# A change to a kernel

A Trainium2 kernel in Tile. Each change is traced through the code before it is run; then its result is given, and at the end why.

## The kernel

This version passes the check below. Parts that the changes do not touch are left out, as marked.

~~~python
from contextlib import ExitStack
import concourse.bass as bass
import concourse.tile as tile
from concourse import mybir
from concourse.masks import make_identity
from concourse._compat import with_exitstack
F32 = mybir.dt.float32
BF = mybir.dt.bfloat16
F16 = mybir.dt.float16
F8 = mybir.dt.float8e4
I32 = mybir.dt.int32
I8 = mybir.dt.int8
# ... lines 13 to 19 left out
P = 128
# ... lines 21 to 45 left out
):
    nc = tc.nc
    N, D = x.shape
    H, _, O = gat_w1.shape
    F = w1.shape[1]
    NT = N // P
    DC = D // P
    FC = F // P
    NB = 512
    NNB = N // NB
# ... lines 56 to 59 left out
    VW = 3 * O
# ... lines 61 to 74 left out
    KR = 2 * H + 1
# ... lines 76 to 87 left out
    with tc.tile_pool(name="ps_x", bufs=4, space=PSUM) as ps_x:
        for q in range(NT // 4):
# ... lines 90 to 93 left out
            for c in range(DC):
                pt = ps_x.tile([P, NB], F32, name="pt")
# ... lines 96 to 105 left out
    def to_rows(dst, cols, k, ps_pool):
        for q in range(NT // 8):
            pr = ps_pool.tile([KR, 8, P], BF, name="pr", tag="turn")
# ... lines 109 to 129 left out
    def row_peaks(peak, t, v, score, ps_pool, pool):
        part = pool.tile([P, H, NNB], F32, name="part")
        for w in range(NNB):
            cols = slice(w * NB, (w + 1) * NB)
# ... lines 134 to 141 left out
    def shift_rows(peak, tops, ps_pool, pool):
        cols = pool.tile([P, NT, KR], BF, name="shift_cols")
# ... lines 144 to 171 left out
    def gat_layer(src_t, dst_t, w, a, first):
        with ExitStack() as layer:
            prep = layer.enter_context(tc.tile_pool(name="prep", bufs=1))
# ... lines 175 to 197 left out
            terms = prep.tile([P, NT, 2 * H], F32, name="terms")
            steep = prep.tile([P, NT, H], F32, name="steep")
            mean = prep.tile([P, DC], F32, name="mean")
            with ExitStack() as scope:
                rows = scope.enter_context(tc.tile_pool(name="rows", bufs=3))
                work = scope.enter_context(tc.tile_pool(name="peak_work", bufs=2))
                once = scope.enter_context(tc.tile_pool(name="peak_once", bufs=1))
                ps_t = scope.enter_context(tc.tile_pool(name="ps_t", bufs=2, space=PSUM))
# ... lines 206 to 231 left out
                for t in range(NT):
                    v = load_rows(rows, t, first)
                    if first:
                        if t % 2 == 0:
                            stage = work.tile([P, NT, 2 * P], BF, name="stage")
                        for q in range(NT // 8):
                            pt = ps_t.tile([P, 8, P], BF, name="pv", tag="turn")
# ... lines 239 to 258 left out
            work = layer.enter_context(tc.tile_pool(name="gat_work", bufs=2))
# ... lines 260 to 262 left out
            ps_m = layer.enter_context(tc.tile_pool(name="ps_m", bufs=2, space=PSUM))
            v_sb = new_values(vals, "v_sb")
            for t in range(NT):
                pv = ps_m.tile([P, NB], F32, name="misc")
# ... lines 267 to 288 left out
            for nb in range(NNB):
                cols = slice(nb * NB, (nb + 1) * NB)
# ... lines 291 to 295 left out
                for c in range(DC):
                    num = tail.tile([P, NB], F32, name="num")
                    den = tail.tile([P, NB], F32, name="den")
                    for hp in range(c * HC // 2, (c + 1) * HC // 2):
                        slope = work.tile([P, 2, NB], F32, name="slope")
                        for j in range(2):
                            h = 2 * hp + j
                            pr = ps_m.tile([P, NB], F32, name="misc")
# ... lines 304 to 375 left out
                    nc.vector.scalar_tensor_tensor(
                        half, num, 0.0, half, op0=ALU.max, op1=ALU.add
                    )
                    nc.vector.tensor_tensor(
                        dst_t[:, c, cols], half, src_t[:, c, cols], op=ALU.add
# ... lines 381 to 412 left out
    def layer_norm(xs, gamma, beta, ps_pool):
# ... lines 414 to 427 left out
        for c in range(DC):
            nc.vector.tensor_tensor(cen[:, c, :], cen[:, c, :], dev, op=ALU.mult)
            nc.vector.tensor_scalar(
# ... lines 431 to 435 left out
                op1=ALU.add,
# ... lines 437 to 441 left out
    ) as ps_q:
        wq_sb = qkv_w.tile([P, DC, 3 * D], F32, name="wq_sb")
        nc.sync.dma_start(wq_sb, w_qkv.rearrange("(c p) e -> p c e", p=P))
        for nb in range(NNB):
            cols = slice(nb * NB, (nb + 1) * NB)
            nc.sync.dma_start(x_spill[nb], feat_a[:, :, cols])
            hn = layer_norm(feat_a[:, :, cols], g1_sb, be1_sb, ps_q)
            for s, to in ((0, q_t), (1, k_t)):
                for c in range(DC):
# ... lines 451 to 459 left out
                    if s == 0:
                        nc.scalar.mul(to[:, c, cols], pq, SCALE)
                    else:
                        nc.vector.tensor_copy(to[:, c, cols], pq)
            for t in range(TB):
                pv = ps_q.tile([P, NB], F32, name="misc")
                for k in range(DC):
                    nc.tensor.matmul(
                        pv[:, :D],
# ... lines 469 to 473 left out
                put_values(v_sb, nb * TB + t, pv[:, :D])
    def head(t, h):
        return t[h % HC * O : (h % HC + 1) * O, h // HC, :]
    with ExitStack() as scope:
        rows = scope.enter_context(tc.tile_pool(name="t_rows", bufs=3))
        work = scope.enter_context(tc.tile_pool(name="t_peak_work", bufs=2))
        once = scope.enter_context(tc.tile_pool(name="t_peak_once", bufs=1))
        ps_p = scope.enter_context(tc.tile_pool(name="t_ps_p", bufs=3, space=PSUM))
        ps_t = scope.enter_context(tc.tile_pool(name="t_ps_t", bufs=2, space=PSUM))
        peak = once.tile([P, NT, H], F32, name="t_peak")
        for t in range(NT):
            v = load_rows(rows, t, False)
            to_bias(v, ALU.is_equal)
            def add_qk(ps, h, cols):
                nc.tensor.matmul(
                    ps,
                    head(q_t, h)[:, t * P : (t + 1) * P],
                    head(k_t, h)[:, cols],
# ... lines 492 to 495 left out
        top = once.tile([P, NT, H], F32, name="t_top")
# ... lines 497 to 499 left out
    work = ctx.enter_context(tc.tile_pool(name="t_work", bufs=2))
# ... lines 501 to 503 left out
    ps_m = ctx.enter_context(tc.tile_pool(name="t_ps_m", bufs=2, space=PSUM))
    for nb in range(NNB):
        cols = slice(nb * NB, (nb + 1) * NB)
# ... lines 507 to 510 left out
        for c in range(DC):
            den = ln.tile([P, NB], F32, name="t_den", tag="dev")
            for hp in range(c * HC // 2, (c + 1) * HC // 2):
                av = ps_a.tile([P, NB], F32, name="av")
                for mt in range(NT):
                    ps = ps_s.tile([P, 2, NB], F32, name="ps")
                    for j in range(2):
                        nc.tensor.matmul(
                            ps[:, j, :],
                            select[:, 2 * hp + j, :],
                            shift[:, cols],
# ... lines 522 to 532 left out
                    for j in range(2):
                        h = 2 * hp + j
                        nc.tensor.matmul(
                            ps[:, j, :],
                            head(k_t, h)[:, mt * P : (mt + 1) * P],
                            head(q_t, h)[:, cols],
# ... lines 539 to 547 left out
        for c in range(DC):
# ... lines 549 to 557 left out
            nc.vector.scalar_tensor_tensor(
                res[:, c, :], res[:, c, :], bp_sb[:, c : c + 1], pp, op0=ALU.add, op1=ALU.add
            )
        hn = layer_norm(res, g2_sb, be2_sb, ps_m)
        HB = NB // 2
# ... lines 563 to 606 left out
class Checks:
# ... lines 608 to 612 left out
    def column(self, rows=P):
        self.n += 1
        return self.ok[:rows, self.n - 1 : self.n]
    def below(self, pool, values, bound):
        top = pool.tile([P, 1], F32, name="check_top", tag="check_top")
        self.nc.vector.tensor_reduce(
            top, values, AX.XY if len(values.shape) == 3 else AX.X, ALU.max,
# ... lines 620 to 622 left out
    def above(self, pool, values, bound):
        low = pool.tile([values.shape[0], 1], F32, name="check_low", tag="check_low")
        self.nc.vector.tensor_reduce(low, values, AX.X, ALU.min)
        self.nc.vector.tensor_scalar(
            self.column(values.shape[0]), low, bound, None, op0=ALU.is_ge
# ... lines 628 to 630 left out
TILES = ((8, 8, 8, 8), (8, 8, 8, 8))
def block_starts(tiles):
    return [sum(tiles[:i]) for i in range(len(tiles))]
class Rows:
    def __init__(self, nc, blocks, tiles):
        self.nc, self.blocks, self.tiles = nc, blocks, tiles
    def load(self, to, at, cols=slice(None)):
        end = at + to.shape[1]
        for block, start, n in zip(self.blocks, block_starts(self.tiles), self.tiles):
            a, b = max(at, start), min(end, start + n)
            if a < b:
                self.nc.sync.dma_start(
                    to[:, a - at : b - at, :],
                    block[(a - start) * P : (b - start) * P, cols].rearrange(
                        "(t p) d -> p t d", p=P
                    ),
                )
@with_exitstack
def graph_attention(
# ... lines 650 to 652 left out
    rows,
# ... lines 654 to 657 left out
    rows_p,
    ident_f,
    handed,
):
    nc = tc.nc
    N = adj.shape[0]
    H, D, O = weights[0][0].shape
    DC = D // P
    NT = N // P
    NL = len(weights)
    STARTS = [block_starts(tiles) for tiles in TILES]
    BT = max(max(tiles) for tiles in TILES)
    W = BT * P
    HB = 512
    NW = W // HB
    G = 4
    PER = HB // P
    NG = NT // G
    V1 = O + 1
    VW = 2 * V1
    dram = ctx.enter_context(tc.tile_pool(name="g_dram", bufs=1, space=DRAM))
    s_d = [dram.tile([H, N], F32, name=f"s_d{l}") for l in range(NL)]
    keep = ctx.enter_context(tc.tile_pool(name="g_keep", bufs=1))
    some = ctx.enter_context(tc.tile_pool(name="g_some", bufs=2))
# ... lines 682 to 684 left out
    ep = ctx.enter_context(tc.tile_pool(name="g_ep", bufs=1))
# ... lines 686 to 690 left out
    vst = [keep.tile([P, G, H, 2 * VW], F16, name=f"vst{q}") for q in range(NG)]
    def turn_bank(shape, dtype):
        return ps.tile(shape, dtype, name="turn", tag="turn", bufs=2)
    spare = []
    def spare_bank():
        spare.append(0)
        return ps.tile([P, 512], F32, name=f"bank{(len(spare) - 1) % 6}")
# ... lines 698 to 702 left out
    pt = turn_bank([P, HB], F32)
    nc.tensor.matmul(pt[:, 0:2], once, tiny, start=True, stop=True)
    nc.vector.tensor_scalar(checks.column(), pt[:, 0:1], 2.0**-20, None, op0=ALU.is_equal)
    bits = keep.tile([P, P], F16, name="g_bits")
    seen = keep.tile([P, 3], F32, name="g_seen")
    for at, pattern in ((0, 0x38), (32, 0x8000), (64, 0x3880), (96, 0x80)):
        nc.vector.memset(bits[at : at + 32].bitcast(U16), pattern)
    pt = turn_bank([P, P], F16)
    nc.tensor.transpose(pt, bits, ident_h)
    for k, pattern in enumerate((0x38, 0x8000, 0x3880)):
        nc.vector.tensor_scalar(
            seen[:, k : k + 1], pt[:, 32 * k : 32 * k + 1].bitcast(U16), float(pattern), None,
# ... lines 715 to 719 left out
    def mask_load(nb, c, i, r=None):
        if r is None:
            r = rows_p.tile([P, 2, G * P], I32, name="g_adj", bufs=3)
        at = STARTS[0][nb] * P + i * 2 * P
        nc.sync.dma_start(
            r,
            adj[at : at + 2 * P, c * G * P : (c + 1) * G * P].rearrange("(k r) m -> k r m", r=2),
        )
        loaded[nb, c, i] = r
    def mask_clip(nb, c, i, load=True):
        v = rows_p.tile([P, G * P, 2], F8, name="adj_8", bufs=5)
        nc.vector.tensor_scalar(
            v.rearrange("p m r -> p r m"),
            loaded.pop((nb, c, i)),
            1.0,
            -(2.0**-30),
            op0=ALU.min,
            op1=ALU.max,
            saturate=False,
        )
# ... lines 740 to 746 stand in the diff
            if nb == 0:
                masks.setdefault((0, 0), []).append(built[nb, c])
        v = clipped.pop((nb, c, i))
# ... lines 750 to 755 stand in the diff
            w = STARTS[0][nb] // PER + i // 2
# ... lines 757 to 762 stand in the diff
        for i in range(NW):
            nc.sync.dma_start(
                b[:, i].rearrange("p g n -> p (g n)").bitcast(U8), mask_d[first + i][c]
            )
        masks.setdefault((l, nb), []).append(b)
    class Layer:
        pass
    layers = []
    coming_rows = {}
    def weights_load(l):
        w, a = weights[l]
        L = Layer()
        L.a_sb = ep.tile([P, H, 2, O], F32, name="e_terms")
        nc.sync.dma_start(
            L.a_sb.rearrange("p h s o -> p (h s o)"), spread(a, [[0, P], [1, H * 2 * O]])
        )
        L.w_ext = keep.tile([P, DC, D + 2 * H], F32, name="g_w_ext")
        for c in range(DC):
            nc.sync.dma_start(
                L.w_ext[:, c, 0:D].rearrange("p (h o) -> p h o", o=O),
                w[:, c * P : (c + 1) * P, :].rearrange("h p o -> p h o"),
            )
        L.terms = keep.tile([P, 2, NT, H], F32, name=f"g_terms{l}")
        L.negd = L.terms[:, 1]
        L.r = keep.tile([P, NT, H], F32, name=f"g_r{l}")
        L.tops = keep.tile([P, NT], F32, name=f"g_tops{l}")
        L.ft = {}
        layers.append(L)
    def weights_steps(l):
        L = layers[l]
        values_ = L.w_ext[:, :, 0:D]
        terms = L.w_ext[:, :, D:].rearrange("p c (k h) -> p c k h", k=2)
        held = {}
        def step_times(k):
            wa = some.tile([P, H, 2, V1], F32, name="g_prod").rearrange("p h i v -> p (h i v)")
            held[k] = wa[:, : DC * D].rearrange("p (c h o) -> p c h o", c=DC, o=O)
            nc.vector.tensor_tensor(
                held[k],
                values_.rearrange("p c (h o) -> p c h o", o=O),
                L.a_sb[:, :, k, :].unsqueeze(1).to_broadcast([P, DC, H, O]),
                op=ALU.mult,
            )
        def step_sums(k):
            nc.vector.tensor_reduce(terms[:, :, k, :], held.pop(k), AX.X, ALU.add)
        def step_ends():
            nc.vector.tensor_scalar(terms[:, :, 1, :], terms[:, :, 1, :], -1.0, None, op0=ALU.mult)
            nc.vector.tensor_scalar(values_, values_, UP, None, op0=ALU.mult)
        steps = []
# ... lines 811 to 839 stand in the diff
                    L.ft[q][:, c, t * P : (t + 1) * P],
                    L.w_ext[:, c, :],
# ... lines 842 to 854 stand in the diff
            if l == 0 and q != 1:
                if t == 0:
                    held["prods"] = ep.tile([P, G, H, 2, V1], F32, name="ev_broad")
                prod = held[t] = held["prods"][:, t]
            else:
                prod = held[t] = some.tile([P, H, 2, V1], F32, name="g_prod")
            by_head = big.rearrange("p i h -> p h i").unsqueeze(3)
            nc.vector.tensor_tensor(
                prod[:, :, :, :O],
                pv[:, :D].rearrange("p (h o) -> p h o", o=O).unsqueeze(2).to_broadcast([P, H, 2, O]),
                by_head.to_broadcast([P, H, 2, O]),
                op=ALU.mult,
            )
            nc.vector.tensor_scalar(prod[:, :, :, O:], by_head, UP, None, op0=ALU.mult)
        def split(t):
            part = held.pop(t).rearrange("p h i v -> p h (i v)")
            halves = vst[q][:, t].rearrange("p h (k v) -> p h k v", k=2)
            if first or t % 2 == 1:
                nc.scalar.copy(halves[:, :, 0, :], part)
# ... lines 874 to 895 stand in the diff
            (L.tops, VALUE_MAX * UP),
            (L.negd, DST_MAX),
            (L.r.rearrange("p t h -> p (t h)"), R_MAX),
        ):
            checks.below(some, values_, bound)
    later = []
    def take(n):
        return [step for _ in range(min(n, len(later))) for step in later.pop(0)]
    def s_fetch(l, nb, p):
        s_b = s_p.tile([P, 2, W], F32, name="s_b")
        first, n = STARTS[l][nb] * P, TILES[l][nb] * P
        for j in range(2):
            row = s_d[l][2 * p + j : 2 * p + j + 1, first : first + n]
            nc.sync.dma_start(s_b[:, j, :n], spread(row, [[0, P], [1, n]]))
        return s_b
    def apart(i):
        l, nb, p, g = groups[i]
        return l > 0 and i < len(groups) - NG and g in ((6,), (1, 6))[p % 2]
    def compare(i):
        l, nb, p, g = groups[i]
        L, s_b = layers[l], s_of[l, nb, p]
        t8 = s8[i] = t_p.tile([P, 2, NW, G, HB], F8, name="t8")
        more = (7, 11, 15, 23, 27, 31) if l == 0 else (3, 7, 11, 15, 19, 23, 27)
        if apart(i):
            u8[i] = [rows_p.tile([P, NW, G, HB], F8, name="g_adj", bufs=3) for j in range(2)]
        def step(k):
            mt = g * G + k
            for j in range(2):
                to = t8[:, j, :, k, :]
                s = s_b[:, j, :].rearrange("p (w n) -> p w n", n=HB)
                negd = L.negd[:, mt, 2 * p + j : 2 * p + j + 1]
                if (j == 1 or mt in more) and not (i == 0 and k == 0):
                    nc.scalar.activation(to.bitcast(I8), s, AF.Sign, bias=negd, scale=-1.0)
                else:
                    nc.vector.tensor_scalar(
                        to, s, negd, -1.0, op0=ALU.is_ge, op1=ALU.mult, saturate=False
                    )
        def mask():
            both = t8.rearrange("p j w g n -> p j (w g n)").bitcast(I32)
            m32 = masks[l, nb][g].rearrange("p w g n -> p (w g n)").bitcast(I32)
            for j, u in enumerate(u8.get(i, ())):
                nc.vector.scalar_tensor_tensor(
                    u.rearrange("p w g n -> p (w g n)").bitcast(I32),
                    t8[:, j].rearrange("p w g n -> p (w g n)").bitcast(I32),
                    -1, m32, op0=ALU.bitwise_xor, op1=ALU.bitwise_and,
                )
            nc.vector.scalar_tensor_tensor(
                both, m32.unsqueeze(1).to_broadcast(list(both.shape)), SIGNS, both,
                op0=ALU.bitwise_or, op1=ALU.bitwise_and,
            )
        return [lambda k=k: step(k) for k in range(G)] + [mask]
    def pair_end(l, nb, p, ev):
        L = layers[l]
        n = TILES[l][nb]
        first = STARTS[l][nb]
# ... lines 951 to 956 stand in the diff
        rest = by_head[:, :, :, VW:]
        def block(name, last):
            return ep.tile([P, BT, 2, last], F32, name=name)[:, :n]
        def step_load():
            held["x"] = block("e_x", O)
            rows[l].load(held["x"].rearrange("p t j o -> p t (j o)"), first, cols)
        def step_add():
            nc.vector.tensor_tensor(
                sums[:, :, :VW], sums[:, :, :VW], sums[:, :, VW:], op=ALU.add
            )
            held["y"], held["ex"] = rest[:, :, :, :V1], rest[:, :, :, V1 : V1 + O]
        def step_scale():
            nc.vector.tensor_tensor(
                held["y"],
                by_head[:, :, :, V1:VW],
                L.r[:, at, 2 * p : 2 * p + 2].unsqueeze(3).to_broadcast(wide),
                op=ALU.mult,
            )
        def step_subtract():
            y = held["y"]
            nc.vector.tensor_tensor(y, y, by_head[:, :, :, :V1], op=ALU.subtract)
        def step_invert():
            y = held["y"]
            checks.above(ep, y[:, :, :, O].rearrange("p t j -> p (t j)"), GAT_DEN_MIN)
            held["inv"] = ep.tile([P, BT, 2], F32, name="e_inv")[:, :n]
            nc.vector.reciprocal(held["inv"], y[:, :, :, O])
        def step_divide():
            z = held["z"] = held["y"][:, :, :, :O]
            nc.vector.tensor_tensor(
                z, z, held["inv"].unsqueeze(3).to_broadcast([P, n, 2, O]), op=ALU.mult
            )
        def step_exp():
            nc.scalar.activation(held["ex"], held["z"], AF.Exp)
        def step_below():
            ex = held["ex"]
            nc.vector.tensor_scalar(ex, ex, 1.0, -1.0, op0=ALU.min, op1=ALU.add)
# ... lines 993 to 998 stand in the diff
            nc.sync.dma_start(
                rows[l + 1].blocks[nb][:, cols].rearrange("(t p) d -> p t d", p=P),
                x.rearrange("p t j o -> p t (j o)"),
# ... lines 1002 to 1008 stand in the diff
        for l in range(NL)
        for nb in range(len(TILES[l]))
        for p in range(H // 2)
        for g in range(NG)
    ]
    per_block = H // 2 * NG
    turns = {}
    own = [(0, c, k) for c in range(NG) for k in range(2 * NW)]
    for c in range(2, NG):
        turns[c - 2] = own[2 * NW * c : 2 * NW * (c + 1)]
    for nb in range(1, len(TILES[0])):
        units = [(nb, c, k) for c in range(NG) for k in range(2 * NW)]
        since = max(NG - 2, (nb - 1) * per_block - 4)
        until = nb * per_block - 4
        for u, unit in enumerate(units):
            turns.setdefault(since + u * (until - since) // len(units), []).append(unit)
    coming = own[: 2 * 2 * NW] + [u for i in sorted(turns) for u in turns[i]]
    prepared = {i: (0, i + 2) for i in range(NG - 2)}
    for l in range(1, NL):
        start = l * len(TILES[0]) * per_block
        for q in range(NG):
            prepared[start + q + (-6 if q < NG - 2 else -3)] = (l, q)
    s_of = {}
    s8, u8 = {}, {}
    def following(l, nb):
        if nb + 1 < len(TILES[l]):
            return l, nb + 1
        return (l + 1, 0) if l + 1 < NL else None
    def load_ahead(n):
        for _ in range(min(n, len(coming))):
            mask_load(*coming.pop(0))
    def fetches(i):
        l, nb, p, g = groups[i]
# ... lines 1042 to 1045 left out
        if g == 5 and l + 1 < NL and nb + 1 == len(TILES[l]) and p + 1 == H // 2:
# ... lines 1047 to 1050 left out
    def begin():
        weights_load(0)
        rows_ahead(0, 0)
        rows_ahead(0, 1)
        units = own[: 2 * 2 * NW]
        del coming[: len(units)]
        for k, u in enumerate(units):
            place = None
            if 3 <= k < 7:
                place = mask_p.tile([P, 2, G * P], I32, name="mask")
            elif k == 7:
                place = t_p.tile([P, 2, G * P], I32, name="t8")
            mask_load(*u, place)
        def clip(k):
# ... lines 1065 to 1099 stand in the diff
        for step in compare(0):
            step()
        for k in range(4, len(units)):
            turn(k)
            mask_clip(*ahead[k - 4])
        for step in compare(1):
            step()
    ev = acc = None
    ordered = {mybir.EngineType.PE, mybir.EngineType.Activation, mybir.EngineType.DVE}
    ctx.enter_context(tc.manual_schedule(engines=ordered))
    with tc.manual_schedule(engines=ordered | {mybir.EngineType.SP}):
        begin()
    for i, (l, nb, p, g) in enumerate(groups):
        if l + 1 < NL and nb == 1 and p == 0 and g == NG - 1:
            weights_load(l + 1)
        fetches(i)
        side = []
        def beside(steps, since, until):
# ... lines 1118 to 1134 stand in the diff
                coming_weights = weights_steps(l + 1)
            beside([coming_weights.pop(0)], 0.3, 0.6)
# ... lines 1137 to 1143 stand in the diff
        beside([lambda u=u: mask_clip(*u) for u in clips], 0.1, 1.0)
        beside(take(4 if l > 0 and nb == 0 and p == 0 else 1), 0.1, 1.0)
        side.sort(key=lambda step: step[0])
        t8, others = s8.pop(i), u8.pop(i, None)
        tiles = TILES[l][nb]
        if g == 0:
            banks = -(-2 * tiles // 3)
            acc = [ps.tile([P, 512], F32, name=f"bank{k}") for k in range(banks)]
            place = []
            for n in range(tiles):
                spots = [divmod(2 * n + j, 3) for j in range(2)]
                place.append([(k, r * 2 * VW) for k, r in spots])
            until = [max(n for n in range(tiles) for k, _ in place[n] if k == b) for b in range(banks)]
            opened = set()
        if g == NG - 1:
            ev = ep.tile([P, 2 * BT, 2 * VW], F32, name="ev_broad")
        for n in range(tiles):
            w, at = n // PER, slice(n % PER * P, (n % PER + 1) * P)
            for m in range(G):
# ... lines 1163 to 1166 left out
                todo = [
                    (k, acc[k][:, o : o + 2 * VW], s_of_m[j], heads[:, j])
                    for j, (k, o) in enumerate(place[n])
                ]
                (k_0, o_0), (k_1, _) = place[n]
                if others:
                    todo = []
                    for j, (k, o) in enumerate(place[n]):
                        to = acc[k][:, o : o + 2 * VW].rearrange("p (k v) -> p k v", k=2)
                        over = heads[:, j].rearrange("p (k v) -> p k v", k=2)[:, :, :V1]
                        todo.append((k, to[:, :, :V1], s_of_m[j], over))
                        todo.append((k, to[:, :, V1:], others[j][:, w, m, at], under[:, j]))
                elif k_0 == k_1:
                    to = acc[k_0][:, o_0 : o_0 + 4 * VW].rearrange(
                        "p (j k v) -> p j k v", j=2, k=2
                    )
                    todo.append((k_0, to[:, :, :, V1:], mask_of_m, under))
                else:
                    for j, (k, o) in enumerate(place[n]):
                        to = acc[k][:, o : o + 2 * VW].rearrange("p (k v) -> p k v", k=2)
                        todo.append((k, to[:, :, V1:], mask_of_m, under[:, j]))
                for at_, (k, to, left, right) in enumerate(todo):
                    last = g == NG - 1 and m == G - 1 and until[k] == n
# ... lines 1190 to 1195 stand in the diff
                        a, b = 3 * k, min(3 * k + 3, 2 * tiles)
                        nc.scalar.copy(
# ... lines 1198 to 1204 stand in the diff
    for step in take(len(later)):
        step()
DEN_MIN = 1e-20
DEN_MAX = 1e20
class Norms:
    def __init__(self, nc, pool, small, ident, vectors):
        self.nc, self.small, self.ident = nc, small, ident
        self.vectors = vectors
        self.sb = {
            name: pool.tile([P, src.shape[0] // P], F32, name=f"n_{name}")
            for name, src in vectors.items()
        }
        self.eps = pool.tile([P, 1], F32, name="n_eps")
        nc.vector.memset(self.eps, LN_EPS)
    def load(self):
        nc = self.nc
        for name, src in self.vectors.items():
            with nc.allow_non_contiguous_dma(reason="one small vector"):
                nc.sync.dma_start(self.sb[name], src.rearrange("(c p) -> p c", p=P))
    def mean(self, xs):
        nc = self.nc
        TB, D = xs.shape[1:]
        mean = self.small.tile([P, TB], F32, name="n_mean")
        nc.vector.tensor_reduce(mean, xs, AX.X, ALU.add)
# ... lines 1229 to 1246 left out
    def normed(self, res, xs, mean, dev):
        nc = self.nc
        nc.vector.reciprocal(dev, dev)
        for t in range(xs.shape[1]):
            nc.vector.tensor_scalar(
# ... lines 1252 to 1255 left out
                op0=ALU.add,
                op1=ALU.mult,
            )
    def turned(self, hn, c, res, pt, which):
        nc = self.nc
        for t in range(res.shape[1]):
            nc.tensor.transpose(
                pt[:, t * P : (t + 1) * P], res[:, t, c * P : (c + 1) * P], self.ident
            )
        nc.scalar.activation(
            hn[:, c, :],
            pt,
# ... lines 1268 to 1271 left out
class Ahead:
    def __init__(self, nc, norms, rows, stage_p, rows_p, w_qkv):
        self.nc, self.norms, self.rows = nc, norms, rows
        self.stage_p, self.rows_p, self.w_qkv = stage_p, rows_p, w_qkv
        self.D = w_qkv.shape[0]
        self.xs, self.hn, self.held = {}, {}, {}
    def weights(self, bank=None):
        self.norms.load()
        self.w = []
        for c in range(self.D // P):
            self.w.append(self.rows_p.tile([P, self.w_qkv.shape[1]], F32, name="g_adj", bufs=3))
            self.nc.sync.dma_start(self.w[c], self.w_qkv[c * P : (c + 1) * P, :])
    def load(self, nb, pool=None):
        if pool is None:
            self.xs[nb] = self.rows_p.tile([P, 4, self.D], F32, name="g_rows")
        else:
            self.xs[nb] = pool.tile([P, 4, self.D], F32, name="u_x")
        self.rows.load(self.xs[nb], 4 * nb)
    def moments(self, nb):
        square = self.rows_p.tile([P, self.D], F32, name="adj_8", bufs=5)
        self.held[nb] = self.norms.moments(self.xs[nb], square)
    def normed(self, nb):
        self.norms.normed(self.xs[nb], self.xs[nb], *self.held.pop(nb))
    def turned(self, nb, c, pt):
        if c == 0:
            self.hn[nb] = self.stage_p.tile([P, self.D // P, 512], F32, name="g_ft", tag="stage")
        self.norms.turned(self.hn[nb], c, self.xs[nb], pt, 1)
    def steps(self):
        def mean(nb):
            self.held[nb] = [self.norms.mean(self.xs[nb])]
        def squares(nb):
            square = self.rows_p.tile([P, self.D], F32, name="adj_8", bufs=5)
            self.held[nb].append(self.norms.squares(self.xs[nb], self.held[nb][0], square))
        def roots():
            for nb in range(2):
                self.norms.root(self.held[nb][1], self.D)
        all_ = [(0, self.weights)]
        for at, step in ((0, self.load), (1, mean), (2, squares)):
            all_ += [(at, lambda bank, nb=nb, step=step: step(nb)) for nb in range(2)]
        all_.append((3, lambda bank: roots()))
        all_ += [(5 + nb, lambda bank, nb=nb: self.normed(nb)) for nb in range(2)]
        all_ += [(7, lambda bank, c=c: self.turned(0, c, bank())) for c in range(self.D // P)]
        return all_
@with_exitstack
def unshifted_transformer(
# ... lines 1317 to 1319 left out
    rows,
# ... lines 1321 to 1330 left out
):
    nc = tc.nc
    N, D = out.shape
    DC = D // P
    F = w1.shape[1]
    FC = F // P
    NT = N // P
    NB = 512
    NNB = N // NB
# ... lines 1340 to 1342 left out
    O = P // HC
# ... lines 1344 to 1355 left out
    with ExitStack() as scope:
        vals = scope.enter_context(tc.tile_pool(name="u_vals", bufs=1))
        k_st = vals.tile([P, DC * HC, N], F16, name="u_k")
        v_sb = vals.tile([P, NT, D], F32, name="u_v")
        blocks = scope.enter_context(tc.tile_pool(name="u_blocks", bufs=2))
        masks = scope.enter_context(tc.tile_pool(name="u_masks", bufs=5))
        block_tiles = {}
        def stack(to, i, order, cols):
            for a, kind in enumerate(order):
                if kind is None:
                    continue
                first = half_d[i, kind, 0, 0:1, cols]
                nc.sync.dma_start(
                    to[a * O : (a + 1) * O],
                    spread(first, [[N, O], [O * N, DC * HC], [1, NB]]),
                )
        def load_queries(nb):
            q_st = blocks.tile([P, DC * HC, NB], F16, name="u_q")
            stack(q_st, 0, (0, 1, 0, 1), slice(nb * NB, (nb + 1) * NB))
            block_tiles[nb] = q_st, []
        def load_chunk(nb, k):
# ... lines 1377 to 1381 left out
            block_tiles[nb][1].append(b)
        with ExitStack() as qkv:
            hv = qkv.enter_context(tc.tile_pool(name="u_hv", bufs=3))
            ps_q = qkv.enter_context(tc.tile_pool(name="u_ps_q", bufs=8, space=PSUM))
# ... lines 1386 to 1388 left out
            for nb in range(2, 6):
                ahead.load(nb, u_x)
            for nb in range(NNB):
                cols = slice(nb * NB, (nb + 1) * NB)
                hn = ahead.hn.pop(nb)
                if nb == 1:
                    for later_nb in range(6, NNB):
                        ahead.load(later_nb, u_x)
                if nb + 1 < NNB:
                    for c in range(DC):
                        ahead.turned(nb + 1, c, ps_q.tile([P, NB], F32, name="misc"))
# ... lines 1400 to 1402 left out
                for i in (1, 0):
                    halves = hv.tile([P, 2, DC, NB], F16, name="u_halves")
                    for c in range(DC):
# ... lines 1406 to 1414 left out
                        nc.scalar.copy(halves[:, 0, c, :], pq)
# ... lines 1416 to 1418 left out
                    for kind in range(2):
                        nc.sync.dma_start(
                            half_d[i, kind, :, :, cols].rearrange("c p n -> p c n"),
                            halves[:, kind],
                        )
                for t in range(TB):
                    pv = ps_q.tile([P, NB], F32, name="misc")
                    for k in range(DC):
                        nc.tensor.matmul(
                            pv[:, :D],
# ... lines 1429 to 1433 left out
                    nc.scalar.copy(v_sb[:, nb * TB + t, :], pv[:, :D])
                for b in (nb - 1,) if nb + 1 < NNB else (nb - 1, nb):
                    if b >= 0:
                        at = slice(b * NB, (b + 1) * NB)
# ... lines 1438 to 1442 left out
                if 2 <= nb < 2 + NT // MC:
                    load_chunk(0, nb - 2)
        pools.close()
        work = scope.enter_context(tc.tile_pool(name="u_work", bufs=10))
# ... lines 1447 to 1472 left out
        def four(to, lefts, es, part, first, last):
            at = slice(part * NB // PARTS, (part + 1) * NB // PARTS)
            for j in range(HC):
                nc.tensor.matmul(
                    to[j * O : (j + 1) * O, at],
                    lefts[j],
                    es[j // 2][:, j % 2, at],
                    start=first and part == 0,
                    stop=last and part == PARTS - 1,
                )
        def weigh(nb, c, mt, es, part):
            if mt == 0 and part == 0:
# ... lines 1485 to 1487 left out
            four(sums_of["av"], lefts, es, part, mt == 0, mt == NT - 1)
            if mt == NT - 1 and part == PARTS - 1:
                num = tail.tile([P, NB], F32, name="u_num", bufs=2)
                nc.scalar.copy(num, sums_of["av"])
# ... lines 1492 to 1494 left out
        def total(nb, c, mt, both, part):
            if mt == 1 and part == 0:
                sums_of["dn"] = ps_a.tile([P, NB], F32, name="u_dn")
            four(sums_of["dn"], [ones] * HC, both, part, mt == 1, mt == NT - 1)
            if mt == NT - 1 and part == PARTS - 1:
                quad_end(nb, c)
        def quad_end(nb, c):
            at = nb * DC + c
            den = tail.tile([P, NB], F32, name="u_den")
            nc.scalar.copy(den, sums_of["dn"])
# ... lines 1505 to 1513 left out
        units = [(nb, c, mt) for nb in range(NNB) for c in range(DC) for mt in range(NT)]
# ... lines 1515 to 1517 left out
        def ready(step, i, es):
            waiting.extend(
                [lambda part=part: step(*units[i], es, part) for part in range(PARTS)]
# ... lines 1521 to 1523 left out
        for i in range(len(units) + 5):
            for u in range(HC // 2):
                if i < len(units):
# ... lines 1527 to 1531 left out
                    es_of.setdefault(i, []).append(weights(*units[i], u))
                    if i % 2 == 1 and not alone(mt):
                        both = work.tile([P, 2, NB], F32, name="u_both", bufs=6)
                        nc.gpsimd.tensor_tensor(both, es_of[i - 1][u], es_of[i][u], op=ALU.add)
                        both_of.setdefault(i, []).append(both)
                if u == 0 and 0 <= i - 2 < len(units):
                    ready(weigh, i - 2, es_of[i - 2])
                if u == 1 and i - 4 in both_of:
                    ready(total, i - 4, both_of.pop(i - 4))
# ... lines 1541 to 1543 left out
                for _ in range(min(count, len(waiting))):
                    waiting.pop(0)()
            if i % 2 == 0 and later:
                later.pop(0)()
        assert not waiting
        while later:
            later.pop(0)()
    with ExitStack() as scope:
# ... lines 1552 to 1554 left out
        ps_m = scope.enter_context(tc.tile_pool(name="u_ps_m", bufs=8, space=PSUM))
# ... lines 1556 to 1564 left out
        inside = big.tile(list(dens.shape), F32, name="u_inside")
# ... lines 1566 to 1600 left out
        first = rows_of(0)
# ... lines 1602 to 1606 left out
        def turned(res_n):
            hn = ln.tile([P, DC, NB], F32, name="ln_cols")
            for c in range(DC):
                norms.turned(hn, c, res_n, ps_m.tile([P, NB], F32, name="misc"), 2)
# ... lines 1611 to 1613 left out
        for nb in range(NNB):
# ... lines 1615 to 1672 left out
):
    nc = tc.nc
    N, D = x.shape
    flags = ctx.enter_context(tc.tile_pool(name="flags", bufs=1))
    count = flags.tile([1, 1], I32, name="unsafe")
    with ExitStack() as scope:
        dram = scope.enter_context(tc.tile_pool(name="layers_d", bufs=1, space=DRAM))
        rows = [Rows(nc, [x], [N // P])]
        for l, tiles in enumerate(TILES):
            blocks = [
# ... lines 1683 to 1688 left out
        some = scope.enter_context(tc.tile_pool(name="checks_p", bufs=1))
# ... lines 1690 to 1696 left out
        rows_p = pools.enter_context(tc.tile_pool(name="g_rows", bufs=2, side="right"))
# ... lines 1698 to 1705 left out
        held = some.tile([P, 1], F32, name="held")
# ... lines 1707 to 1725 left out
def kernel(**inputs):
# ... lines 1727 to 1733 left out
    for name in _INS:
        a = _np.ascontiguousarray(inputs[name])
        arrays[f"in_{name}_dram"] = a
        args.append(
            nc.dram_tensor(
# ... lines 1739 to 1741 left out
    for i, (shape, dtype) in enumerate(_OUTS):
        dt = _mybir.dt.from_np(_np.dtype(dtype))
        args.append(nc.dram_tensor(f"out_{i}_dram", shape, dt, kind="ExternalOutput").ap())
# ... lines 1745 to 1749 left out
~~~

## The check

Each version is built for the chip and then run in the instruction-level simulator with its race detector on. The run must end, and the outputs must be finite and agree with the reference within bounds. A version can fail by a data race, a semaphore race, a deadlock, NaN or inf, wrong values, a read of memory that it has not written, or a refusal by the build. The simulator fills memory that was never written with NaN and refuses most reads of bytes that still belong to an earlier tile. Tile gives a tile its slot at its first write; tiles of one tag take their slots in the order in which the code first writes them, while other ready work may be reordered; a deadlock over slots is found when the kernel is built. The race detector takes semaphore waits and drains, with what follows from them, as order. Queue order serves between TensorE's matmuls and transposes, except in the row-tile case below; on another engine it does not order a compute instruction's write after an earlier compute instruction's read, whatever the distance. It also counts as data races, when nothing orders them, two engines on one PSUM bank and 32-partition quadrant, reads included; two matmuls from different row tiles of one tiling mode into one bank and quadrant; and two Pool instructions in which different Q7 cores both read or both write the same 16 partitions, the cores being counted from each operand's start partition. A wait on an engine's compute instruction covers its earlier compute instructions. Most reads of SBUF or PSUM bytes last written under another tensor's name are refused, padding included.

## Change 1, to the kernel above

~~~diff
--- before.py
+++ after.py
@@ -740,7 +740,8 @@
         clipped[nb, c, i] = v.rearrange("p m r -> p (m r)").bitcast(F16)
         if load:
             load_ahead(1)
-    def mask_turn(nb, c, i):
+    turned = {}
+    def turn_out(nb, c, i):
         if i == 0:
             pool, name = (mask_p, "mask") if nb == 0 else (stage_p, "stage")
             built[nb, c] = pool.tile([P, NW, G, HB], F8, name=name)
@@ -750,6 +751,9 @@
         pt = turn_bank([P, G, P], F16)
         for m in range(G):
             nc.tensor.transpose(pt[:, m, :], v[:, m * P : (m + 1) * P], ident_h)
+        turned[nb, c, i] = pt
+    def turn_in(nb, c, i):
+        pt = turned.pop((nb, c, i))
         to = built[nb, c][:, i // 2].bitcast(U16)
         nc.scalar.activation(to[:, :, i % 2 * P : (i % 2 + 1) * P], pt.bitcast(U16), AF.Copy)
         if i % 2 == 1:
@@ -757,6 +761,9 @@
             nc.sync.dma_start(
                 mask_d[w][c], built[nb, c][:, i // 2].rearrange("p g n -> p (g n)").bitcast(U8)
             )
+    def mask_turn(nb, c, i):
+        turn_out(nb, c, i)
+        turn_in(nb, c, i)
     def mask_fetch(l, nb, c):
         b = mask_p.tile([P, NW, G, HB], F8, name="mask")
         first = STARTS[l][nb] // PER
@@ -811,29 +818,29 @@
         for k in range(2):
             steps += [lambda k=k: step_times(k), lambda k=k: step_sums(k)]
         return steps + [step_ends]
-    def rows_ahead(l, q):
+    def rows_ahead(l, q, width=D):
         if q < NG:
-            coming_rows[l, q] = rows_p.tile([P, G, D], F32, name="g_rows")
-            rows[l].load(coming_rows[l, q], G * q)
+            r = coming_rows[l, q] = rows_p.tile([P, G, D], F32, name="g_rows")
+            rows[l].load(r[:, :, :width], G * q, slice(0, width))
     def preparation(l, q, bank, first=False):
         L = layers[l]
         held = {}
-        def features(c):
+        def features_out(c):
             if c == 0:
                 L.ft[q] = stage_p.tile([P, DC, HB], F32, name="g_ft", tag="stage")
-            pt = bank()
+            pt = held["f", c] = bank()
             for t in range(G):
                 nc.tensor.transpose(
                     pt[:, t * P : (t + 1) * P], coming_rows[l, q][:, t, c * P : (c + 1) * P], ident_f
                 )
-            nc.scalar.copy(L.ft[q][:, c, :], pt)
             if c == DC - 1:
                 del coming_rows[l, q]
-                if (l > 0 or q > 1) and (l == 0 or q + 1 != NG - 2):
+                if (l > 0 or q > 1) and (l == 0 or q + 1 < NG - 2):
                     rows_ahead(l, q + 1)
-        def values(t):
-            at = G * q + t
-            pv = bank()
+        def features_in(c):
+            nc.scalar.copy(L.ft[q][:, c, :], held.pop(("f", c)))
+        def values_out(t):
+            pv = held["v", t] = bank()
             for c in range(DC):
                 nc.tensor.matmul(
                     pv[:, : D + 2 * H],
@@ -842,13 +849,16 @@
                     start=(c == 0),
                     stop=(c == DC - 1),
                 )
-            nc.scalar.copy(
-                L.terms[:, :, at, :], pv[:, D : D + 2 * H].rearrange("p (k h) -> p k h", k=2)
-            )
+        def values_in(t):
+            at = G * q + t
+            pv = held.pop(("v", t))
             big = some.tile([P, 2, H], F32, name="g_big", bufs=4)
             for i, scale in enumerate((-1.0, -LRELU)):
                 nc.scalar.activation(big[:, i, :], pv[:, D + H : D + 2 * H], AF.Exp, scale=scale)
             nc.scalar.activation(L.r[:, at, :], pv[:, D : D + H], AF.Exp, scale=LRELU - 1.0)
+            nc.scalar.copy(
+                L.terms[:, :, at, :], pv[:, D : D + 2 * H].rearrange("p (k h) -> p k h", k=2)
+            )
             nc.vector.tensor_reduce(
                 L.tops[:, at : at + 1], pv[:, :D], AX.X, ALU.max, apply_absolute_value=True
             )
@@ -874,22 +884,21 @@
             else:
                 nc.vector.tensor_copy(halves[:, :, 0, :], part)
             nc.gpsimd.tensor_tensor(halves[:, :, 1, :], part, halves[:, :, 0, :], op=ALU.subtract)
-        def term_rows():
-            pr = bank()[: G * H, :P]
+        def term_rows_out():
+            pr = held["r"] = bank()[: G * H, :P]
             nc.tensor.transpose(
                 pr, L.terms[:, 0, G * q : G * (q + 1)].rearrange("p t h -> p (t h)"), ident_f
             )
+        def term_rows_in():
             sr = some.tile([G * H, P], F32, name="g_sr", bufs=1)
-            nc.scalar.copy(sr, pr)
+            nc.scalar.copy(sr, held.pop("r"))
             for t in range(G):
                 at = (G * q + t) * P
                 nc.sync.dma_start(s_d[l][:, at : at + P], sr[t * H : (t + 1) * H])
-        steps = [lambda c=c: features(c) for c in range(DC)]
-        for t in range(G):
-            steps.append(lambda t=t: values(t))
-            if t > 0:
-                steps.append(lambda t=t: split(t - 1))
-        return steps + [term_rows, lambda: split(G - 1)]
+        features = [(lambda c=c: features_out(c), lambda c=c: features_in(c)) for c in range(DC)]
+        values = [(lambda t=t: values_out(t), lambda t=t: values_in(t)) for t in range(G)]
+        splits = [lambda t=t: split(t) for t in range(G)]
+        return features, values, splits, (term_rows_out, term_rows_in)
     def check_values(l):
         L = layers[l]
         for values_, bound in (
@@ -951,6 +960,7 @@
         at = slice(first, first + n)
         cols = slice(2 * p * O, (2 * p + 2) * O)
         held = {}
+        keeps = l + 1 < NL and first + n == NT and p + 1 == H // 2
         wide = [P, n, 2, V1]
         sums = ev[:, : 2 * n]
         by_head = sums.rearrange("p (t j) v -> p t j v", j=2)
@@ -993,6 +1003,20 @@
         def step_above():
             ex = held["ex"]
             nc.vector.scalar_tensor_tensor(ex, held["z"], 0.0, ex, op0=ALU.max, op1=ALU.add)
+        def step_out_and_keep():
+            x, ex = held["x"], held["ex"]
+            for k in range(n // G):
+                to = coming_rows[l + 1, first // G + k][:, :, cols]
+                nc.vector.tensor_tensor(
+                    to.rearrange("p t (j o) -> p t j o", j=2),
+                    x[:, k * G : (k + 1) * G], ex[:, k * G : (k + 1) * G], op=ALU.add,
+                )
+                nc.sync.dma_start(
+                    rows[l + 1].blocks[nb][k * G * P : (k + 1) * G * P, cols].rearrange(
+                        "(t p) d -> p t d", p=P
+                    ),
+                    to,
+                )
         def step_out():
             x = held["x"]
             nc.vector.tensor_tensor(x, x, held["ex"], op=ALU.add)
@@ -1002,7 +1026,8 @@
             )
         later.extend([
             [step_load, step_add], [step_scale], [step_subtract], [step_invert, step_divide],
-            [step_exp], [step_below, step_above], [step_out],
+            [step_exp], [step_below, step_above],
+            [step_out_and_keep if keeps else step_out],
         ])
     groups = [
         (l, nb, p, g)
@@ -1065,35 +1090,36 @@
             mask_clip(*units[k], load=False)
         def turn(k):
             mask_turn(*units[k])
-        first, second = (preparation(0, q, spare_bank, True) for q in range(2))
-        for step in first[:DC] + second[:DC]:
-            step()
+        def both(use):
+            use[0]()
+            use[1]()
+        (f_0, v_0, part_0, row_0), (f_1, v_1, part_1, row_1) = (
+            preparation(0, q, spare_bank, True) for q in range(2)
+        )
+        for use in f_0 + f_1:
+            both(use)
         for step in weights_steps(0):
             step()
-        del first[:DC], second[:DC]
-        value = [[steps[k] for k in (0, 1, 3, 5)] for steps in (first, second)]
-        part = [[steps[k] for k in (2, 4, 6, 8)] for steps in (first, second)]
-        row = [steps[7] for steps in (first, second)]
-        for step in value[0][:2]:
-            step()
+        for use in v_0[:2]:
+            both(use)
         for k in range(2):
             clip(k)
-            value[0][2 + k]()
-        row[0]()
+            both(v_0[2 + k])
+        both(row_0)
         for k in range(4):
-            value[1][k]()
-            part[0][k]()
+            both(v_1[k])
+            part_0[k]()
             if k < 2:
                 clip(2 + k)
             if k > 1:
-                part[1][k - 2]()
-        row[1]()
+                part_1[k - 2]()
+        both(row_1)
         s_of[0, 0, 0] = s_fetch(0, 0, 0)
         rows_ahead(0, 2)
         for k in range(4):
             turn(k)
             if k < 2:
-                part[1][2 + k]()
+                part_1[2 + k]()
             clip(4 + k)
         load_ahead(3)
         ahead = turns[0]
@@ -1118,17 +1144,35 @@
             for k, step in enumerate(steps):
                 side.append((since + (until - since) * (k + 0.5) / len(steps), step))
         made = prepared.get(i)
-        if i + 1 in prepared and prepared[i + 1][0] > 0:
-            if prepared[i + 1][1] in (0, NG - 2):
-                rows_ahead(*prepared[i + 1])
+        if i + 1 in prepared and prepared[i + 1][0] > 0 and prepared[i + 1][1] == 0:
+            rows_ahead(*prepared[i + 1])
+        if l > 0 and (nb, p, g) == (0, 0, 0):
+            for q in (NG - 2, NG - 1):
+                rows_ahead(l, q, D - 2 * O)
+        turning = list(turns.get(i, ()))
         if made:
-            steps = preparation(*made, lambda: turn_bank([P, 512], F32))
+            features, values, splits, term_rows = preparation(
+                *made, lambda: turn_bank([P, 512], F32)
+            )
+            uses = list(features)
+            delay = 0.3 if turning else 0.6
+            for t in range(G):
+                if turning:
+                    u = turning.pop(0)
+                    uses.append((lambda u=u: turn_out(*u), lambda u=u: turn_in(*u)))
+                uses.append(values[t])
+            uses.append(term_rows)
+            slot = 0.9 / len(uses)
+            for k, use in enumerate(uses):
+                side.append(((k + 0.5) * slot, use[0]))
+                side.append(((k + 0.5 + delay) * slot, use[1]))
+                if use in values:
+                    side.append(((k + 2.0 + delay) * slot, splits[values.index(use)]))
             if made[1] == NG - 1:
-                steps.append(lambda: check_values(made[0]))
-            beside(steps, 0.0, 0.9)
+                side.append((0.99, lambda: check_values(made[0])))
         if i + 2 < len(groups):
             steps = compare(i + 2)
-            beside(steps[:-1], 0.25 if made else 0.0, 0.95)
+            beside(steps[:-1], 0.3 if made else 0.0, 0.95)
             beside(steps[-1:], 0.96, 1.0)
         if l + 1 < NL and nb == 1 and p == 1 and g < 5:
             if g == 0:
@@ -1137,7 +1181,7 @@
         if i >= len(groups) - NG:
             mine = [step for at, step in handed if at == g]
             beside([lambda step=step: step(lambda: turn_bank([P, HB], F32)) for step in mine], 0.0, 0.9)
-        beside([lambda u=u: mask_turn(*u) for u in turns.get(i, ())], 0.0, 0.9)
+        beside([lambda u=u: mask_turn(*u) for u in turning], 0.0, 0.9)
         clips = turns.get(i + 2, ()) if i >= NG - 2 else turns.get(i + 1, ())
         if i == NG - 2:
             clips = turns.get(i + 1, []) + clips
@@ -1190,6 +1234,10 @@
                     last = last and all(k != other[0] for other in todo[at_ + 1 :])
                     nc.tensor.matmul(to, left, right, start=k not in opened, stop=last)
                     opened.add(k)
+                while side and side[0][0] * tiles * G < n * G + m + 1 and not (
+                    n == tiles - 1 and m == G - 1
+                ):
+                    side.pop(0)[1]()
             if g == NG - 1:
                 for k in range(banks):
                     if until[k] == n:
@@ -1198,7 +1246,7 @@
                             ev[:, a:b].rearrange("p s v -> p (s v)"),
                             acc[k][:, : (b - a) * 2 * VW],
                         )
-            while side and (n == tiles - 1 or side[0][0] * tiles < n + 1):
+            while side and n == tiles - 1:
                 side.pop(0)[1]()
         if g == NG - 1:
             pair_end(l, nb, p, ev)
~~~

### Trace

**Step 1, the hunks.**
- `mask_turn` splits into `turn_out` (PE, tag `turn`) and `turn_in` (ACT copy, DMA), joined by dict `turned`.
- `rows_ahead` gains `width`; the next-load condition becomes `q + 1 < NG - 2` for l > 0.
- `preparation` splits the features, values and term rows steps into out/in halves, moves the `L.terms` copy behind the Exps, and returns four groups.
- `pair_end` gains `step_out_and_keep`, which writes the last head pair into `coming_rows` (tag `g_rows`).
- `begin` is rewritten for pairs.
- The group loop places rows 6 and 7 at the layer start, interleaves turns with preparation, and moves splits and compares in time.
- Side steps are now emitted inside the m loop.

**Step 2, sizes.** TILES sums to 32, so NT = 32, G = 4, NG = 8, W = 1024, HB = 512, NW = 2. The constants H and D are not printed as numbers; H = 8, D = 256, O = 32, DC = 2 fit the code and are assumed. Then `per_block` = 32 and layer 1 starts at i = 128.

**Step 3, begin.** The old order was features 0 and 1, weights, the values of 0, row 0, then the values of 1 with parts between them, row 1 and the last parts of 1. The new `both(use)` calls give the same sequence, and `turn(k)` still runs out then in. `v_1[2]` wants a third `g_prod` while `part_1[0]` comes later. Does DVE block for ever? With `first` true, `split` uses ACT and Pool only; ACT does not need that DVE product to reach the split, so the slot is freed. The moved `L.terms` copy remains on ACT inside `values_in`, before `both(row_0)` reads it.

**Step 4, can `turn` run out of its two slots?** Uses k go out at (k + 0.5)·slot and in at (k + 0.5 + delay)·slot, with delay 0.3 or 0.6. Both are below 1, so each in precedes the next out. Leftover mask turns could fall between the halves. For i = 0..5, `turns[i]` has 4 units and the loop over t pops all four. nb = 1 units begin at `max(NG - 2, -4)` = 6, and nb = 3 units end before i = 92. Preparations for layer 1 sit at 122..127, 131, 132, where `turns` is empty. Nothing else takes a turn bank in between; the `handed` steps run only in the last eight groups.

**Step 5, layer 0 timing.** Group i prepares q = i + 2 and also issues `compare(i + 2)`, which reads `L.negd` for those same tiles. There are 11 uses: f0 f1 m0 v0 m1 v1 m2 v2 m3 v3 row; slot = 0.9/11 = 0.0818. `values_in(t)` falls at (3 + 2t + 0.8)·0.0818: 0.311, 0.475, 0.638, 0.802. Compare steps fall at 0.3 + 0.65(k + 0.5)/4: 0.381, 0.544, 0.706, 0.869. Every write is issued before its reader. The compare's mask step is at 0.98; the last `turn_in` is at 8.8·0.0818 = 0.72, so `masks[0, 0][g]` is filled by then.

**Step 6, `g_prod`, two slots, and `ev_broad`.** Without turning, slot = 0.9/7. In units of slot, `values_in(t)` is at k + 1.1, `split(t)` at k + 2.6, and `values_in(t + 2)` at k + 3.1. Two products live at most. In layer 0, i = 0..5, the products use `ev_broad`; the last split is at 11.3·0.0818 = 0.925, and `ev` is taken at i = 7. `weights_steps(1)` runs at i = 40..44, away from both.

**Step 7, other orders inside preparation.** `features_in(1)` at 1.8 (2.1) precedes `values_out(0)` at 3.5 (2.5). `values_in(3)` at 9.8 (6.1) precedes `term_rows_out` at 10.5 (6.5). The last split without turning is at 7.6·0.1286 = 0.977, before `check_values` at 0.99. Each `vst[q]` is refilled after its last layer-0 use: q = 0 at i = 122 against use at 120, q = 5 at 127 against 125. q = 6 at 131 is used at 134.

**Step 8, `adj_8`, five slots.** Four clips are pending at a group's start. New clips come at 0.2125, 0.4375, 0.6625, 0.8875; turns go out at 0.205, 0.368, 0.532, 0.695. The fourth new clip needs three releases and four have been issued.

**Step 9, `g_rows`, two slots.** At i = 121 `rows_ahead(1, 0)` runs. The q = 0..4 preparations chain loads up to q = 5, and q = 5 (i = 127) chains none. At i = 128 both 6 and 7 are loaded, in slots whose readers were issued at 126 and 127. `Ahead.load` uses the tag only at the end, after i = 132.

**Step 10, are the missing 64 columns written in time?** The load covers columns 0..191. `pair_end(0, 3, 3)` is called at the end of i = 127 with `keeps` true (24 + 8 = 32, p + 1 = 4). `take(4)` runs four entries at 128 and three at 129, so the out step is issued at 129. It uses `coming_rows[1, 6]` and `[1, 7]` (24 // 4 + k), created at 128, and columns 192..255. `features_out` for q = 6 reads at 131, q = 7 at 132. All bytes are written under the same tile. Were the 192 loaded columns ready in DRAM? p = 2's seven entries are taken one a group at 120..126, so its `step_out` precedes.

**Step 11, legality and slot reuse of that write.** `to` is [P, 4, 2, 32]; `x` and `ex` slices have the same shape, SBUF F32 on DVE. The DMA is [P, 4, 64] on both sides, rows k·512 on within block 3. Could DVE write the slot while PE still reads (1, 4) or (1, 5)? The DVE reduces in those preparations wait for value matmuls behind the transposes, and a wait on PE covers its earlier instructions. The DRAM write reads `to` after the DVE write, a tracked dependence.

**Step 12, emission inside the m loop.** PE transposes now sit between accumulating matmuls. The Trainium skill's page on PSUM limits a `first_mm` clear to the bank written; turn banks are separate from the six `acc` banks, so `opened` stays valid. ACT and DVE reads of one `pv` bank remain ordered by Tile's bank tracking. The final flush happens at n = tiles − 1, after the evacuation copies, so no step is lost.

**Step 13, names.** `turned`, `held["f", c]`, `held["v", t]` and integer keys do not collide. `turning` is a copy, so `turns` stays intact for the clips. `made[0]` is called in the same iteration.

**Step 14, weighing.** No failure is found. The riskiest access is the DVE write into partly loaded `coming_rows` tiles, closed by `take(4 ...)` placing it at 129, before 131. Compare against `negd` is next, closed by the 0.3 start. What remains is the unprinted sizes and pool depths. The forecast is a pass.

Verdict before the run: it passes the check (chance of passing: 86 in 100).

### Result

The version passed the check. It also gave the right result on a Trainium2 chip.

## Why change 1 passed

A near version read memory that it had not written, or went out of bounds:

~~~text
RuntimeError: Attempt to read data for sbuf tensor g_terms0_172 (id: 31) accessed memory that's uninitialized
~~~

From that version to this one:

~~~diff
--- before.py
+++ after.py
@@ -1156,22 +1156,22 @@
             )
             uses = list(features)
-            own_turns = [
-                (lambda u=u: turn_out(*u), lambda u=u: turn_in(*u)) for u in turning
-            ]
-            turning = []
-            for k in range(2):
-                uses += own_turns[2 * k : 2 * k + 2] + values[2 * k : 2 * k + 2]
+            delay = 0.3 if turning else 0.6
+            for t in range(G):
+                if turning:
+                    u = turning.pop(0)
+                    uses.append((lambda u=u: turn_out(*u), lambda u=u: turn_in(*u)))
+                uses.append(values[t])
             uses.append(term_rows)
             slot = 0.9 / len(uses)
             for k, use in enumerate(uses):
                 side.append(((k + 0.5) * slot, use[0]))
-                side.append(((k + 1.1) * slot, use[1]))
+                side.append(((k + 0.5 + delay) * slot, use[1]))
                 if use in values:
-                    side.append(((k + 2.6) * slot, splits[values.index(use)]))
+                    side.append(((k + 2.0 + delay) * slot, splits[values.index(use)]))
             if made[1] == NG - 1:
                 side.append((0.99, lambda: check_values(made[0])))
         if i + 2 < len(groups):
             steps = compare(i + 2)
-            beside(steps[:-1], 0.25 if made else 0.0, 0.95)
+            beside(steps[:-1], 0.3 if made else 0.0, 0.95)
             beside(steps[-1:], 0.96, 1.0)
         if l + 1 < NL and nb == 1 and p == 1 and g < 5:
~~~

The tightest place is layer 0, groups i = 0 to 5. Each prepares q = i + 2 and in the same group emits `compare(i + 2)`, whose `negd = L.negd[:, mt, ...]` lies in `g_terms0`. Only `values_in(t)` fills it, and `side` is sorted by position, so position decides which comes first.

With eleven uses, `slot` is 0.0818. The near version put two turns before two values, so `values_in` fell at 0.417, 0.499, 0.745, 0.826. Its compare steps from 0.25 fell at 0.3375, 0.5125, 0.6875, 0.8625. Steps 0 and 2 therefore read unwritten terms, which matches the message on `g_terms0`; the first read is likely mt 8 at i = 0.

Here `uses.append(values[t])` follows each single turn. `values_in` falls at 0.311, 0.475, 0.638, 0.802, before compares at 0.381, 0.544, 0.706, 0.869. By count (not run), the interleaving alone already restores the order: with the old offsets, 0.335 comes before 0.3375. The delay of 0.3 and the start of 0.3 widen the margin.

The rule comes from the message and the check: a read must be emitted after its write. Layer 1 has slack: group 128 is compared at i = 126 and its terms are prepared at 122.

The trace in hindsight. Step 5 decided it, and its positions recount correctly. Step 14 is false in "closed by the 0.3 start": with the old start of 0.25 the compares fall at 0.3375, 0.5125, 0.6875, 0.8625, still after 0.311, 0.475, 0.638, 0.802. The interleaving in `uses` closes it. Step 14 also ranked the partly loaded `coming_rows` tiles above this place; the near run failed at the terms. Step 5 left out layer 1 compares, which are safe: the latest, q = 6 and 7, are prepared at 131 and 132 and compared at 132 and 133. Step 2 assumed H, D and O. The pass settles the doubts over `turn`, `adj_8` and `g_rows` slots for this check, and the chip gave the right result.

To carry over. When a change spreads producer and consumer steps over a group by fractional positions, compute every producer's and consumer's position for each t under the sort, including the order of other uses placed between them.
